# A change to a kernel

A Trainium2 kernel in raw Bass. Each change is traced through the code before it is run; then its result is given, and at the end why.

## The inputs

From the reference program:

~~~python
kernel_name = 'mk_flamingo_gated_d1_seqx_r4_69a3da'
~~~

The reference program's inputs, by name, type and shape:

~~~text
x: float32 [8, 256, 1024]
ctx_4096: float32 [8, 256, 1024]
g_xattn: float32 [1]
g_ffn: float32 [1]
L0_xattn_Wt: float32 [256, 256]
L0_xattn_Wp: float32 [256, 256]
L0_xattn_Wg: float32 [256, 256]
L0_xattn_Wz: float32 [256, 32]
L0_xattn_gn_w: float32 [256]
L0_xattn_gn_b: float32 [256]
L0_ffn_A_w: float32 [512, 1024]
L0_ffn_B_w: float32 [1024, 512]
L0_ffn_Wq_w: float32 [16, 1024]
L0_ffn_keys: float32 [64, 16]
~~~

## The kernel

This version passes the check below. Parts that the changes do not touch are left out, as marked.

~~~python
import concourse.bass as bass
from concourse import mybir
from contextlib import ExitStack
import math
def flamingo_block(nc, x, ctx, xT, cT, wt, wzT, wpT, wg, aT, bT, wq, keysT, norms, out):
    f32 = mybir.dt.float32
    f32r = mybir.dt.float32r
    ALU = mybir.AluOpType
    ACT = mybir.ActivationFunctionType
    NB, T, P, D = x.shape
    C = T * P
    HALF = 512
    NH = D // HALF
    GROUP = 32
    GPT = P // GROUP
    NN = aT.shape[2]
    RD, NE = keysT.shape
    RANK = NN // NE
    KD = D // P
    KN = NN // P
    KH = KD // 2
    ZC = NN + NE
    ZH = ZC // 2
    E0 = ZH // RANK
    E1 = NE - E0
    EPS = 1e-5
    FFN_SCALE = 32 / 16
    TAKEN = -3.0e38
    USES = T * NH
    N_LOTS = KD + KN * NH
    with ExitStack() as stack:
        def sb(name, shape, dt=f32):
            return stack.enter_context(nc.sbuf_tensor(name, shape, dt))
# ... lines 34 to 38 left out
        def sem(name):
            return stack.enter_context(nc.semaphore(name))
        def sems(name, n):
            return [sem(f"{name}{i}") for i in range(n)]
        A_hi, A_lo, A_raw = split("A", [P, KD, ZC])
        with nc.sbuf_tensor("xT_first", [P, KD, C], f32) as xT_first, nc.sbuf_tensor("cT_first", [P, KD, C], f32) as cT_first:
# ... lines 45 to 48 left out
        Wg_sb = sb("Wg_sb", [P, T, C])
        x_sb, c_sb = sb("x_sb", [P, T, D]), [sb(f"c_sb{i}", [P, T, D]) for i in range(2)]
        c_hi, c_lo = sb("c_hi", [P, T, D], f32r), sb("c_lo", [P, T, D], f32r)
        xT_hi, xT_lo, xT_raw = split("xT", [P, KD, C])
        cT_hi, cT_lo, cT_raw = split("cT", [P, KD, C])
        uw = [sb(f"uw{i}", [P, T, D]) for i in range(2)]
        hT_hi, hT_lo = sb("hT_hi", [P, T, KD * P], f32r), sb("hT_lo", [P, T, KD * P], f32r)
        zg_sb = sb("zg_sb", [P, NN])
        zT_hi, zT_lo = sb("zT_hi", [P, T, KN * P], f32r), sb("zT_lo", [P, T, KN * P], f32r)
# ... lines 58 to 63 stand in the diff
        gnw_t, gnb_t = sb("gnw_t", [P, T]), sb("gnb_t", [P, T])
        x_st, x_mv = sb("x_st", [P, T, NH * 6]), sb("x_mv", [P, T, 2])
        x_ve, x_rs, neg_x = sb("x_ve", [P, T]), sb("x_rs", [P, T]), sb("neg_x", [P, T])
        c_sum, beta = sb("c_sum", [P, T]), sb("beta", [P, T])
        u_st, u_mv, neg_u = sb("u_st", [P, T, NH * 6]), sb("u_mv", [P, T, 2]), sb("neg_u", [P, T])
        w_sq, w_ve, w_rs = sb("w_sq", [P, T]), sb("w_ve", [P, T]), sb("w_rs", [P, T])
        u_dev = sb("u_dev", [P, T])
        att_var, va = sb("att_var", [P, 2 * T]), sb("va", [P, 2 * T])
        att, a2 = sb("att", [P, T]), sb("a2", [P, T])
        y_ve, y_rs = sb("y_ve", [P, T]), sb("y_rs", [P, T])
        slope, kappa, kappa0 = sb("slope", [P, T]), sb("kappa", [P, T]), sb("kappa0", [P, T])
# ... lines 75 to 78 left out
        flat0 = uw[0][:, :, :].rearrange("p t d -> p (t d)")
        wt_nat = flat0[:, 0:HALF].rearrange("p (t c) -> p t c", t=T)
# ... lines 81 to 86 stand in the diff
                return A_hi[:, j, 0:NN], A_lo[:, j, 0:NN], A_raw[:, j, 0:NN]
            h, i = divmod(j - KD, KN)
            cols = slice(h * HALF, (h + 1) * HALF)
            return B_hi[:, i, cols], B_lo[:, i, cols], B_raw[:, i, cols]
        z_ps = [stack.enter_context(nc.psum_tensor(f"z_ps{i}", [P, HALF], f32)) for i in range(2)]
        t_ps = [stack.enter_context(nc.psum_tensor(f"t_ps{i}", [P, HALF], f32)) for i in range(2)]
        w_ps = [stack.enter_context(nc.psum_tensor(f"w_ps{i}", [P, HALF], f32)) for i in range(4)]
# ... lines 94 to 106 left out
        pool_set, pool_step, dve_step = sem("pool_set"), sem("pool_step"), sem("dve_step")
# ... lines 108 to 117 left out
        gram_done, cb_done, cb_s, M_fixed, M_hi_s, M_lo_s = (
            sem("gram_done"), sem("cb_done"), sem("cb_s"), sem("M_fixed"), sem("M_hi_s"), sem("M_lo_s"))
        u_done, u_mean, u_copied, u_stats = sem("u_done"), sem("u_mean"), sem("u_copied"), sem("u_stats")
        n_done, mean_sum, mean_read, att_rows, u_rows = (
            sem("n_done"), sem("mean_sum"), sem("mean_read"), sem("att_rows"), sem("u_rows"))
        va_sum, va_read, y_var, y_rstd = sem("va_sum"), sem("va_read"), sem("y_var"), sem("y_rstd")
        w_done, w_squared, w_rstd, kappa_done, res_done = (
            sem("w_done"), sem("w_squared"), sem("w_rstd"), sem("kappa_done"), sem("res_done"))
        hT_done, hT_hi_s, hT_lo_s = sem("hT_done"), sem("hT_hi_s"), sem("hT_lo_s")
        z_done, max_done, exp_done, zg_done = sem("z_done"), sem("max_done"), sem("exp_done"), sem("zg_done")
# ... lines 128 to 133 stand in the diff
        def from_second(n, t):
            return T * (n - 1) + t + 1
        def from_third(n, h):
            return NH * (n - 2) + h + 1
        def per_use(n, k):
            return USES * n + k + 1
        def half_of(h):
            return slice(h * KH, (h + 1) * KH)
        def use(k):
# ... lines 143 to 155 stand in the diff
                for h in range(NH):
                    if n >= 2 and h == 0:
                        sp.wait_ge(gram_done, per_tile(n - 1, T - 1))
                    sp.dma_start(xT_raw[:, half_of(h), :], xT[n][:, half_of(h), :]).then_inc(xT_in[h], 16)
                    sp.dma_start(cT_raw[:, half_of(h), :], cT[n][:, half_of(h), :]).then_inc(cT_in[h], 16)
            def load_first_transposes():
                for h in range(NH):
                    sp.dma_start(xT_first[:, half_of(h), :], xT[0][:, half_of(h), :]).then_inc(first_xT_in[h], 16)
                    sp.dma_start(cT_first[:, half_of(h), :], cT[0][:, half_of(h), :]).then_inc(first_cT_in[h], 16)
            def load_x(n):
                for t in range(T):
                    if n > 0:
                        sp.wait_ge(xt_done, per_tile(n - 1, t))
# ... lines 169 to 175 stand in the diff
                for h in range(NH):
                    cols = slice(h * HALF, (h + 1) * HALF)
                    sp.dma_start(c_sb[0][:, :, cols],
                                 ctx[0].rearrange("t p d -> p t d")[:, :, cols]).then_inc(c_in[h], 16)
            def load_lot(j):
                source = aT[j] if j < KD else bT[(j - KD) % KN][:, (j - KD) // KN * HALF:((j - KD) // KN + 1) * HALF]
                sp.dma_start(lot(j)[2], source).then_inc(lot_in[j], 16)
            def store(n, t):
                sp.wait_ge(out_added, per_use(n, NH * t + NH - 1))
                sp.dma_start(out[n, t], uw[n % 2][:, t, :]).then_inc(stored[t], 16)
# ... lines 186 to 190 left out
            sp.dma_start(Wp_raw[:, :, :], wpT).then_inc(wp_in, 16)
            sp.dma_start(Wg_sb[:, :, :], wg).then_inc(wg_in, 16)
# ... lines 193 to 196 left out
            load_x(1)
            for j in range(KD + KN, N_LOTS):
# ... lines 199 to 212 stand in the diff
                sp.dma_start(out[NB - 1, t][:, cols], uw[(NB - 1) % 2][:, t, cols]).then_inc(stored[t], 16)
            for t in range(T):
                sp.wait_ge(stored[t], 16 * (NB - 1 + NH))
        @block.gpsimd
        def _(pool):
            pool.memset(ident[:, :], 0.0).then_inc(pool_set, 1)
# ... lines 219 to 244 left out
            def cT_low(h, n):
                transposes_low(h, n, cT_hi, cT_lo, cT_raw, cT_hi_s, cT_lo_s)
            def c_low(n):
                for t in range(T):
                    pool.wait_ge(c_hi_s, per_tile(n, t))
                    for cols in pieces():
                        last = pool.tensor_tensor(c_lo[:, t, cols], c_sb[n % 2][:, t, cols],
                                                  c_hi[:, t, cols].bitcast(f32), ALU.subtract)
                    last.then_inc(c_lo_s, 1)
            def x_shift(n):
                pool.wait_ge(beta_done, n + 1)
                for t in range(T):
                    pool.tensor_scalar(x_sb[:, t, :], x_sb[:, t, :], 1.0, beta[:, t:t + 1], ALU.mult,
                                       ALU.add).then_inc(x_shifted, 1)
            def x_add(n):
                for t in range(T):
                    pool.wait_ge(c_scaled, per_tile(n, t))
                    for cols in pieces():
                        last = pool.tensor_tensor(c_sb[n % 2][:, t, cols], c_sb[n % 2][:, t, cols], x_sb[:, t, cols],
                                                  ALU.add)
                    last.then_inc(xt_done, 1)
            def x_root(n):
                pool.wait_ge(x_var, n + 1)
                pool.tensor_tensor(x_rs[:, :], x_ve[:, :], minus_half[:, :], ALU.pow).then_inc(x_rstd, 1)
            def y_root(n):
                pool.wait_ge(y_var, n + 1)
                pool.tensor_tensor(y_rs[:, :], y_ve[:, :], minus_half[:, :], ALU.pow).then_inc(y_rstd, 1)
            def w_root(n):
# ... lines 273 to 278 stand in the diff
            lot_low(0)
            lot_low(1)
            y_root(0)
            pool.wait_ge(w_done, per_tile(0, T - 1))
            for j in range(KH + 1, KD):
# ... lines 284 to 290 left out
            x_root(1)
            x_add(1)
            y_root(1)
            pool.wait_ge(w_done, per_tile(1, T - 1))
            xT_low(0, 2)
            cT_low(0, 2)
# ... lines 297 to 315 stand in the diff
            act.dma_start(wq_sb, wq).then_inc(wq_in, 16)
            act.dma_start(keys_sb, keysT).then_inc(keys_in, 16)
            act.dma_start(norms_sb[:, :], norms).then_inc(norms_in, 16)
            def xT_high(h, n):
                act.wait_ge(xT_in[h], 16 * n)
                act.activation(xT_hi[:, half_of(h), :], xT_raw[:, half_of(h), :], ACT.Copy).then_inc(xT_hi_s, 1)
            def cT_high(h, n):
                act.wait_ge(cT_in[h], 16 * n)
                act.activation(cT_hi[:, half_of(h), :], cT_raw[:, half_of(h), :], ACT.Copy).then_inc(cT_hi_s, 1)
            def c_high(t, n):
                if n == 1:
                    act.wait_ge(c_hi_s, per_tile(0, t))
                    act.wait_ge(cb_done, 1)
                elif n > 1:
                    act.wait_ge(u_done, per_use(n - 1, USES - 1))
                if n == 0:
                    for h in range(NH):
                        act.wait_ge(c_in[h], 16)
                else:
                    act.wait_ge(c_in[n % 2 * T + t], 16 * (n // 2 + 1))
                act.activation(c_hi[:, t, :], c_sb[n % 2][:, t, :], ACT.Copy,
                               accum_out=c_sum[:, t:t + 1]).then_inc(c_hi_s, 1)
            def cb_copy(n):
# ... lines 339 to 345 stand in the diff
                    act.activation(att_var[:, T + t:T + t + 1], u_dev[:, t:t + 1], ACT.Identity, scale=u_dev[:, t:t + 1],
                                   bias=u_mv[:, t, 1:2]).then_inc(u_rows, 1)
            def M_high(n):
                act.wait_ge(x_rstd, n + 1)
                for t in range(T):
                    act.wait_ge(M_fixed, per_tile(n, t))
                    act.activation((M_first if n == 0 else M_hi)[:, t, :], gram_bank(n, t)[:, 0:C], ACT.Copy,
                                   scale=x_rs[:, t:t + 1]).then_inc(M_hi_s, 1)
            def u_copy(n):
                for k in u_uses(n):
                    t, cols = use(k)
                    if k % NH == 0:
                        act.wait_ge(u_mean, u_tile(n, t))
                        if n > 1:
# ... lines 360 to 367 stand in the diff
                    if n > 0:
                        act.wait_ge(w_squared, per_tile(n, t) - 1)
                    act.activation(squares, uw[n % 2][:, t, :], ACT.Square, scale=1.0 / math.sqrt(D),
                                   accum_out=w_sq[:, t:t + 1]).then_inc(w_squared, 1)
            def hT_high(t, n):
                for g in range(2):
                    act.wait_ge(hT_done, per_use(n, 2 * t + g))
                    act.activation(hT_hi[:, t, g * HALF:(g + 1) * HALF], t_ps[g][:, :],
                                   ACT.Copy).then_inc(hT_hi_s, 1)
            def offsets(n):
                act.wait_ge(w_done, per_tile(n, 0))
                for t in range(T):
                    act.activation(kappa0[:, t:t + 1], beta[:, t:t + 1], ACT.Identity, scale=-1.0,
                                   bias=gnb_t[:, t:t + 1]).then_inc(kappa0_done, 1)
                act.wait_ge(kappa0_done, per_tile(n, T - 1))
                for t in range(T):
                    act.activation(kappa[:, t:t + 1], u_dev[:, t:t + 1], ACT.Identity, scale=slope[:, t:t + 1],
                                   bias=kappa0[:, t:t + 1]).then_inc(kappa_done, 1)
            def residual(n):
                act.wait_ge(kappa_done, per_tile(n, T - 1))
                act.wait_ge(w_squared, per_tile(n, T - 1))
                act.wait_ge(hT_done, per_use(n, USES - 1))
                for t in range(T):
                    act.activation(uw[n % 2][:, t, :], uw[n % 2][:, t, :], ACT.Identity,
                                   bias=kappa[:, t:t + 1]).then_inc(res_done, 1)
# ... lines 393 to 401 left out
            def exps(t, n):
                act.wait_ge(max_done, per_tile(n, t))
                act.activation(gate_space(t, n)[0], sc[:, :], ACT.Exp, bias=neg_max[:, 0:1]).then_inc(exp_done, 1)
            def zT_high(t, n):
                act.wait_ge(zT_done, per_tile(n, t))
                act.activation(zT_hi[:, t, :], t_ps[0][:, :], ACT.Copy).then_inc(zT_hi_s, 1)
# ... lines 408 to 450 left out
            residual(0)
            xT_high(0, 2)
            cT_high(0, 2)
            xT_high(1, 2)
            hT_high(0, 1)
            cT_high(1, 2)
# ... lines 457 to 484 stand in the diff
            exps(1, NB - 1)
            zT_high(1, NB - 1)
        @block.vector
        def _(dve):
# ... lines 489 to 498 left out
            def x_plus_ctx(n):
                dve.wait_ge(c_lo_s, from_second(n, T - 1))
                for t in range(T):
                    dve.wait_ge(x_shifted, per_tile(n - 2, t))
                    dve.scalar_tensor_tensor(c_sb[n % 2][:, t, :], c_sb[n % 2][:, t, :], tg[:, 0:1], x_sb[:, t, :],
                                             ALU.mult, ALU.add).then_inc(xt_done, 1)
# ... lines 505 to 515 left out
            def x_stats(n):
                for t in range(T):
                    x_row_stats(t, n)
                x_moments(n)
            def minus_means(n):
                dve.wait_ge(c_hi_s, per_tile(n, T - 1))
                if n > 0:
                    dve.wait_ge(kappa_done, per_tile(n - 1, T - 1))
                dve.scalar_tensor_tensor(beta[:, :], c_sum[:, :], ntg[:, 0:1], x_mv[:, :, 0],
                                         ALU.mult, ALU.subtract).then_inc(beta_done, 1)
            def gram_fix(n):
                dve.wait_ge(cb_s, n + 1)
                settle()
                for t in range(T):
                    dve.wait_ge(gram_done, per_tile(n, t))
                    dve.scalar_tensor_tensor(gram_bank(n, t)[:, 0:C], cb_sb[:, :], neg_x[:, t:t + 1], gram_bank(n, t)[:, 0:C],
                                             ALU.mult, ALU.add).then_inc(M_fixed, 1)
            def M_low(n):
                for t in range(T):
                    dve.wait_ge(M_hi_s, per_tile(n, t))
                    dve.scalar_tensor_tensor(M_lo[:, t, :], gram_bank(n, t)[:, 0:C], x_rs[:, t:t + 1],
                                             M_hi[:, t, :].bitcast(f32), ALU.mult, ALU.subtract).then_inc(M_lo_s, 1)
            def u_statistics(n):
                for t in u_tiles(n):
                    for h in range(NH):
                        k = NH * t + h
                        dve.wait_ge(u_done, u_use(n, k))
                        step(dve.bn_stats(u_st[:, t, 6 * h:6 * h + 6], w_ps[k][:, :]))
                    settle()
                    instruction = dve.bn_aggr(u_mv[:, t, :], u_st[:, t, :])
                    instruction.then_inc(u_stats, 1)
                    dve.wait_ge(u_stats, u_tile(n, t))
                    dve.tensor_scalar(neg_u[:, t:t + 1], u_mv[:, t, 0:1], -1.0, None, ALU.mult).then_inc(u_mean, 1)
            def att_reduce(n):
                dve.wait_ge(n_done, n + 1)
# ... lines 551 to 559 stand in the diff
                dve.tensor_tensor(u_dev[:, :], u_mv[:, :, 0], t_ps[1][:, 0:T], ALU.subtract).then_inc(mean_read, 1)
                if n >= 2:
                    dve.wait_ge(mean_read, n + 1)
                    step(dve.tensor_tensor(a2[:, :], u_dev[:, :], u_dev[:, :], ALU.mult))
                    settle()
                    dve.tensor_tensor(att_var[:, T:2 * T], a2[:, :], u_mv[:, :, 1], ALU.add).then_inc(u_rows, T)
            def slopes(n, meanwhile=None):
                dve.wait_ge(va_sum, n + 1)
                dve.tensor_copy(va[:, :], t_ps[1][:, 0:2 * T]).then_inc(va_read, 1)
# ... lines 569 to 574 left out
                for t in range(T):
                    last = dve.tensor_scalar(y_ve[:, t:t + 1], a2[:, t:t + 1], va[:, T + t:T + t + 1], EPS,
                                             ALU.mult, ALU.add)
                last.then_inc(y_var, 1)
                if meanwhile:
                    meanwhile()
                dve.wait_ge(y_rstd, n + 1)
# ... lines 582 to 592 stand in the diff
                    dve.wait_ge(u_copied, u_use(n, NH * t + NH - 1))
                    dve.wait_ge(xt_done, per_tile(n, t))
                    dve.scalar_tensor_tensor(uw[n % 2][:, t, :], uw[n % 2][:, t, :], slope[:, t:t + 1],
                                             c_sb[n % 2][:, t, :], ALU.mult, ALU.add).then_inc(w_done, 1)
            def hT_low(t, n, halves=range(2)):
                for g in halves:
                    at = (slice(None), t, slice(g * HALF, (g + 1) * HALF))
# ... lines 600 to 605 stand in the diff
                                  ALU.subtract).then_inc(zT_lo_s, 1)
            def gate(t, n):
# ... lines 608 to 623 left out
                step(dve.scalar_tensor_tensor(eg[:, :], sc2[:, :], TAKEN, ex, ALU.is_equal, ALU.mult,
                                              accum_out=g_sum[:, :]))
                settle()
                step(dve.reciprocal(g_rec, g_sum[:, :]))
# ... lines 628 to 637 stand in the diff
                        banks[i][:, 0:k * RANK].rearrange("p (e r) -> p e r", r=RANK), g_scale[:, :],
                        eg[:, e:e + k].unsqueeze(2).to_broadcast([P, k, RANK]), ALU.mult, ALU.mult)
                last.then_inc(zg_done, 1)
            def add_out(k, n):
                t, cols = use(k)
                dve.wait_ge(res_done, per_tile(n, t))
                dve.wait_ge(out_done, per_use(n, k))
# ... lines 645 to 648 left out
            for g in range(GPT):
                rows = slice(g * GROUP, g * GROUP + GROUP)
# ... lines 651 to 698 left out
            slopes(1)
# ... lines 700 to 702 left out
            hT_low(0, 1)
            add_out(2, 0)
# ... lines 705 to 731 stand in the diff
            gate(1, NB - 1)
            add_out(0, NB - 1)
            zT_low(1, NB - 1)
            for k in range(1, USES):
                add_out(k, NB - 1)
        @block.tensor
        def _(pe):
            def whole_gram(n, between={}):
                rows, columns = ((xT_first, cT_first), (xT_raw, cT_raw))[n]
# ... lines 741 to 754 left out
            def gram(n):
                for t in range(T):
                    pe.wait_ge(out_added, per_use(n - 2, t))
                    for k in range(KD):
                        if k % KH == 0 and t == 0:
                            pe.wait_ge(xT_lo_s, from_third(n, k // KH))
                            pe.wait_ge(cT_lo_s, from_third(n, k // KH))
                        for a, c in ((xT_hi, cT_hi), (xT_hi, cT_lo), (xT_lo, cT_hi)):
                            last = pe.matmul(gram_bank(n, t)[:, 0:C], a[:, k, t * P:(t + 1) * P], c[:, k, :],
                                             start=(k == 0 and a is xT_hi and c is cT_hi),
                                             stop=(k == KD - 1 and a is xT_lo))
# ... lines 766 to 775 stand in the diff
                pe.wait_ge(wu_s, 1)
                for k in range(USES):
                    t, cols = use(k)
                    if t == 0:
                        pe.wait_ge(c_in[k], 16)
                    for c in range(T):
                        last = pe.matmul(w_ps[k][:, :], Wu_first[:, c, t * P:(t + 1) * P], c_sb[0][:, c, cols],
                                         start=(c == 0), stop=(c == T - 1))
                    last.then_inc(u_done, 1)
# ... lines 785 to 792 stand in the diff
                    if n == 1:
# ... lines 794 to 799 stand in the diff
                        for w, v in ((Wu_hi, c_hi), (Wu_hi, c_lo), (Wu_lo, c_hi)):
                            last = pe.matmul(w_ps[k][:, :], w[:, c, rows], v[:, c, cols],
                                             start=(c == 0 and w is Wu_hi and v is c_hi),
                                             stop=(c == T - 1 and w is Wu_lo))
                    last.then_inc(u_done, 1)
                    if i in between:
                        between[i]()
            def first_n():
                pe.wait_ge(wp_in, 16)
                pe.wait_ge(M_hi_s, per_tile(0, T - 1))
                for t in range(T):
                    for c in range(T):
                        last = pe.matmul(z_ps[0][:, t * C:(t + 1) * C], Wp_raw[:, c, t * P:(t + 1) * P],
                                         M_first[:, c, :], start=(c == 0), stop=(c == T - 1))
                last.then_inc(n_done, 1)
            def n_product(n):
                pe.wait_ge(M_lo_s, from_second(n, T - 1))
# ... lines 817 to 827 stand in the diff
            def group_means(n):
                pe.wait_ge(u_stats, per_tile(n, T - 1))
                pe.wait_ge(cb_s, n + 1)
                pe.matmul(t_ps[1][:, 0:T], group_mean[:, :], u_mv[:, :, 0], start=True,
                          stop=True).then_inc(mean_sum, 1)
            def group_att_var(n):
                pe.wait_ge(att_rows, per_tile(n, T - 1))
                pe.wait_ge(u_rows, per_tile(n, T - 1))
                pe.matmul(t_ps[1][:, 0:2 * T], group_mean[:, :], att_var[:, :], start=True,
                          stop=True).then_inc(va_sum, 1)
            def hT(t, n):
                for g in range(2):
                    if n == 0 and g == 0:
                        pe.wait_ge(w_half, t + 1)
                    else:
                        pe.wait_ge(w_done, per_tile(n, t))
                    if t > 0:
                        pe.wait_ge(hT_lo_s, per_use(n, g))
                    elif g == 0 and n > 0:
# ... lines 847 to 858 stand in the diff
                    if n == 0 and t == 0 and not low:
                        by_dve = range(2, KH + 1)
                        pe.wait_ge(lot_lo_s if k in by_dve else lot_lo_p,
                                   k - 1 if k in by_dve else k + 1 if k < 2 else k - len(by_dve) + 1)
                    for w in (A_hi,) if low else (A_hi, A_lo):
                        for i in range(2):
                            last = pe.matmul(banks[i][:, 0:ZH], (hT_lo if low else hT_hi)[:, t, k * P:k * P + P],
# ... lines 866 to 869 left out
                last.then_inc(z_done, 1)
            def zT(t, n):
                pe.wait_ge(zg_done, per_tile(n, t))
                if t == 0:
                    pe.wait_ge(hT_lo_s, per_use(n, USES - NH))
# ... lines 875 to 881 stand in the diff
                pe.wait_ge(zT_hi_s, per_tile(n, t))
                if n + 1 < NB:
                    pe.wait_ge(u_copied, u_use(n + 1, k))
                for j in range(KN):
                    if n == 0 and t == 0:
                        pe.wait_ge(lot_lo_p, KH + 1 + KN * k + j + 1)
# ... lines 888 to 894 left out
                for j in range(KN):
                    last = pe.matmul(w_ps[k][:, :], zT_lo[:, t, j * P:(j + 1) * P], B_hi[:, j, cols], start=False,
# ... lines 897 to 931 left out
            group_means(1)
            out_product(0, 0)
            n_product(1)
            zT(1, 0)
            out_product(1, 0, {1: lambda: group_att_var(1)})
# ... lines 937 to 957 stand in the diff
            z_product(1, last_n, {(KD - 2, 0): lambda: zT(0, last_n)})
            out_product(0, last_n)
            out_product(1, last_n, {2: lambda: zT(1, last_n)})
            out_product(2, last_n)
            out_product(3, last_n)
def kernel(**inputs):
    import numpy as np
    import concourse.bacc as bacc
# ... lines 966 to 971 stand in the diff
    wz = np.asarray(inputs["L0_xattn_Wz"])
    wzT = np.zeros((128, 2, 128), np.float32)
# ... lines 974 to 981 left out
    laid = {
        "x": x.reshape(8, 2, 128, 1024),
        "ctx": ctx.reshape(8, 2, 128, 1024),
        "xT": columns(x),
        "cT": columns(ctx),
        "wt": rows(np.asarray(inputs["L0_xattn_Wt"])),
# ... lines 988 to 996 stand in the diff
    nc = bacc.Bacc("TRN2", target_bir_lowering=False, num_devices=1)
    arrays, views = {}, []
    for name in laid:
        a = np.ascontiguousarray(laid[name])
# ... lines 1001 to 1006 left out
~~~

## The check

Each version is built for the chip and then run in the instruction-level simulator with its race detector on. The run must end, and the outputs must be finite and agree with the reference within bounds. A version can fail by a data race, a semaphore race, a deadlock, NaN or inf, wrong values, a read of memory that it has not written, or a refusal by the build. The simulator fills memory that was never written with NaN and refuses most reads of bytes that still belong to an earlier tile.

## Change 1, to the kernel above

~~~diff
--- before.py
+++ after.py
@@ -58,6 +58,8 @@
         M_hi, M_lo = sb("M_hi", [P, T, C], f32r), sb("M_lo", [P, T, C], f32r)
         cb_sb, products = sb("cb_sb", [P, C]), sb("products", [P, T, C])
         stage = sb("stage", [P, D + NE])
+        w_scratch = nc.dram_tensor("w_scratch", (T, P, D), f32).ap()
+        z_scratch = nc.dram_tensor("z_scratch", (T, P, NN), f32).ap()
         ident, group_mean = sb("ident", [P, P]), sb("group_mean", [P, P])
         minus_half, eps = sb("minus_half", [P, T]), sb("eps", [P, T])
         norms_sb, tg, tg2, ntg = sb("norms_sb", [P, 2 + 2 * T]), sb("tg", [P, 2]), sb("tg2", [P, 1]), sb("ntg", [P, 1])
@@ -81,6 +83,7 @@
         wz_sb = flat0[:, HALF:HALF + T * P].rearrange("p (t o) -> p t o", t=T)
         wq_sb, keys_sb = stage[0:RD, 0:D], stage[0:RD, D:D + NE]
         Wu_first = products
+        z_turned = products[:, :, :].rearrange("p t c -> p (t c)")
         M_first = zg_sb[:, :].rearrange("p (t c) -> p t c", t=T)
         def lot(j):
             if j < KD:
@@ -128,6 +131,7 @@
         zT_done, zT_hi_s, zT_lo_s = sem("zT_done"), sem("zT_hi_s"), sem("zT_lo_s")
         out_done, out_added = sem("out_done"), sem("out_added")
         kappa0_done, w_half = sem("kappa0_done"), sem("w_half")
+        w_out, w_back, z_out, z_back = sems("w_out", T), sems("w_back", T), sems("z_out", T), sems("z_back", T)
         block = stack.enter_context(nc.Block())
         def per_tile(n, t):
             return T * n + t + 1
@@ -143,13 +147,23 @@
             t, h = divmod(k, NH)
             return t, slice(h * HALF, (h + 1) * HALF)
         def u_tiles(n):
-            return (1, 0) if n == 1 else range(T)
+            return (1, 0) if n > 0 else range(T)
         def u_uses(n):
             return [NH * t + h for t in u_tiles(n) for h in range(NH)]
         def u_tile(n, t):
             return per_tile(n, list(u_tiles(n)).index(t))
         def u_use(n, k):
             return per_use(n, u_uses(n).index(k))
+        def turned_h(n):
+            return n >= 2
+        def turned_z(t, n):
+            return 1 <= n < NB - 1 and not (t == 1 and n == NB - 2)
+        def n_bank(n):
+            return z_ps[0] if n < 2 else t_ps[0]
+        def cb_bank(n):
+            return t_ps[1] if n < 3 else z_ps[1]
+        def parts(a):
+            return a.rearrange("p (c j) -> p j c", c=P)
         @block.sync
         def _(sp):
             def load_transposes(n):
@@ -169,7 +183,9 @@
                     sp.dma_start(x_sb[:, t, :], x[n, t]).then_inc(x_in[t], 16)
             def load_c(n):
                 for t in range(T):
-                    if n > 1:
+                    if n > 1 and turned_h(n - 2):
+                        sp.wait_ge(hT_done, per_use(n - 2, NH * t + 1))
+                    elif n > 1:
                         sp.wait_ge(w_done, per_tile(n - 2, t))
                     sp.dma_start(c_sb[n % 2][:, t, :], ctx[n, t]).then_inc(c_in[n % 2 * T + t], 16)
             def load_first_c():
@@ -199,14 +215,49 @@
                 load_lot(j)
             load_transposes(1)
             load_c(2)
-            for b in range(NB - 1):
-                if b + 2 < NB:
-                    load_transposes(b + 2)
-                    load_x(b + 2)
-                if b + 3 < NB:
-                    load_c(b + 3)
-                for t in range(T):
-                    store(b, t)
+            def back(scratch, i):
+                return scratch.rearrange("(g r) (i d) -> i r g d", g=4, i=4)[i]
+            def turn_z(t, n):
+                sp.wait_ge(zg_done, per_tile(n, t))
+                sp.dma_start(z_scratch[t], zg_sb[:, :]).then_inc(z_out[t], 16)
+                sp.wait_ge(z_out[t], 16 * n)
+                if t > 0:
+                    sp.wait_ge(zT_done, per_tile(n, t - 1))
+                elif n > 1:
+                    sp.wait_ge(zT_done, per_tile(n - 1, T - 1))
+                for i in range(4):
+                    sp.dma_start(z_turned[32 * i:32 * i + 32, :].rearrange("r (g d) -> r g d", g=4),
+                                 back(z_scratch[t], i)).then_inc(z_back[t], 16)
+            def turn_w(n):
+                for t in range(T):
+                    sp.wait_ge(w_done, per_tile(n, t))
+                    sp.dma_start(w_scratch[t], uw[n % 2][:, t, :]).then_inc(w_out[t], 16)
+                for t in range(T):
+                    sp.wait_ge(w_out[t], 16 * (n - 1))
+                    for i in range(4):
+                        sp.dma_start(c_sb[n % 2][32 * i:32 * i + 32, t, :].rearrange("r (g d) -> r g d", g=4),
+                                     back(w_scratch[t], i)).then_inc(w_back[t], 16)
+            load_transposes(2)
+            load_x(2)
+            load_c(3)
+            for t in range(T):
+                store(0, t)
+            for b in range(1, NB - 1):
+                m = b + 1
+                if b > 1 and m + 1 < NB:
+                    load_x(m + 1)
+                turn_z(0, b)
+                if b == 1:
+                    load_transposes(m + 1)
+                    load_x(m + 1)
+                turn_w(m)
+                if turned_z(1, b):
+                    turn_z(1, b)
+                store(b, 0)
+                if m + 2 < NB:
+                    load_c(m + 2)
+                    load_transposes(m + 2)
+                store(b, 1)
             for k in range(USES):
                 t, cols = use(k)
                 sp.wait_ge(out_added, per_use(NB - 1, k))
@@ -273,6 +324,8 @@
                 pool.wait_ge(w_squared, per_tile(n, T - 1))
                 step(pool.tensor_tensor(w_ve[:, :], w_sq[:, :], eps[:, :], ALU.add))
                 settle()
+                if n > 1:
+                    pool.wait_ge(zg_done, per_tile(n - 1, T - 1))
                 pool.tensor_tensor(w_rs[:, :], w_ve[:, :], minus_half[:, :], ALU.pow).then_inc(w_rstd, 1)
             x_root(0)
             x_add(0)
@@ -297,19 +350,27 @@
             xT_low(1, 2)
             w_root(1)
             cT_low(1, 2)
+            x_root(2)
+            c_low(2)
+            x_shift(2)
             for m in range(2, NB):
-                x_root(m)
-                c_low(m)
-                x_shift(m)
                 if m + 1 < NB:
                     xT_low(0, m + 1)
                     cT_low(0, m + 1)
-                y_root(m)
+                if m == 2:
+                    y_root(m)
                 if m + 1 < NB:
                     xT_low(1, m + 1)
+                    cT_low(1, m + 1)
+                if m > 2:
+                    y_root(m)
+                if m + 1 < NB:
+                    pool.wait_ge(w_done, per_tile(m, T - 1))
+                    c_low(m + 1)
                 w_root(m)
                 if m + 1 < NB:
-                    cT_low(1, m + 1)
+                    x_root(m + 1)
+                    x_shift(m + 1)
         @block.scalar
         def _(act):
             act.dma_start(wz_sb, wzT).then_inc(wz_in, 16)
@@ -339,7 +400,7 @@
                 act.wait_ge(cb_done, n + 1)
                 if n > 0:
                     act.wait_ge(M_fixed, per_tile(n - 1, T - 1))
-                act.activation(cb_sb[:, :], t_ps[1][:, 0:C], ACT.Copy).then_inc(cb_s, 1)
+                act.activation(cb_sb[:, :], cb_bank(n)[:, 0:C], ACT.Copy).then_inc(cb_s, 1)
             def u_variance(n):
                 act.wait_ge(mean_read, n + 1)
                 for t in range(T):
@@ -360,8 +421,8 @@
                             act.wait_ge(stored[t], 16 * (n - 1))
                     act.activation(uw[n % 2][:, t, cols], w_ps[k][:, :], ACT.Identity,
                                    bias=neg_u[:, t:t + 1]).then_inc(u_copied, 1)
-            def w_square(n):
-                for t in range(T):
+            def w_square(n, tiles=range(T)):
+                for t in tiles:
                     act.wait_ge(w_done, per_tile(n, t))
                     unused = (zT_hi, zT_lo)[t][:, :, :].rearrange("p t n -> p (t n)")
                     squares = unused if n == 0 else stage[:, 0:D]
@@ -457,28 +518,44 @@
             w_square(1)
             hT_high(1, 1)
             offsets(1)
+            def transposes_high(n):
+                for h in range(NH):
+                    xT_high(h, n)
+                    cT_high(h, n)
             for b in range(1, NB - 1):
-                m, nn = b + 1, b + 2
-                for t in range(T):
-                    c_high(t, m)
-                residual(b)
-                exps(0, b)
-                cb_copy(m)
-                M_high(m)
+                m = b + 1
+                if b == 1:
+                    for t in range(T):
+                        c_high(t, m)
+                    residual(b)
+                    exps(0, b)
+                    cb_copy(m)
+                    M_high(m)
+                    u_copy(m)
+                    transposes_high(m + 1)
+                else:
+                    if m + 1 < NB:
+                        transposes_high(m + 1)
+                    residual(b)
+                    exps(0, b)
+                    u_copy(m)
+                if m + 1 < NB:
+                    for t in range(T):
+                        c_high(t, m + 1)
                 zT_high(0, b)
+                w_square(m, (0,))
                 exps(1, b)
-                if nn < NB:
-                    xT_high(0, nn)
-                    cT_high(0, nn)
-                u_copy(m)
-                zT_high(1, b)
-                if nn < NB:
-                    xT_high(1, nn)
-                    cT_high(1, nn)
-                w_square(m)
+                w_square(m, (1,))
+                offsets(m)
+                if not turned_z(1, b):
+                    zT_high(1, b)
                 hT_high(0, m)
                 hT_high(1, m)
-                offsets(m)
+                if turned_z(1, b):
+                    zT_high(1, b)
+                if m + 1 < NB:
+                    cb_copy(m + 1)
+                    M_high(m + 1)
             residual(NB - 1)
             exps(0, NB - 1)
             zT_high(0, NB - 1)
@@ -551,9 +628,9 @@
                 if n == 0:
                     dve.wait_ge(wu_lo_s, 1)
                 for t in range(T):
-                    last = dve.tensor_tensor_reduce(out=products[:, t, :], in0=z_ps[0][:, t * C:(t + 1) * C],
-                                                    in1=Wg_sb[:, t, :], scale=1.0, scalar=0.0, op0=ALU.mult,
-                                                    op1=ALU.add, accum_out=att_var[:, t:t + 1])
+                    rows = n_bank(n)[:, t * C:(t + 1) * C]
+                    last = dve.tensor_tensor_reduce(out=rows, in0=rows, in1=Wg_sb[:, t, :], scale=1.0, scalar=0.0,
+                                                    op0=ALU.mult, op1=ALU.add, accum_out=att_var[:, t:t + 1])
                     last.then_inc(att_rows, 1)
             def group_deviation(n):
                 dve.wait_ge(mean_sum, n + 1)
@@ -582,11 +659,11 @@
                 step(dve.tensor_tensor(slope[:, :], att[:, :], y_rs[:, :], ALU.mult))
                 settle()
             def first_w(k):
-                t, cols = use(k)
-                dve.wait_ge(u_copied, per_use(0, k))
+                t, g = divmod(k, NH)
+                rows, sums = (parts(a[0][:, t, :])[:, g * KH:(g + 1) * KH, :] for a in (uw, c_sb))
+                dve.wait_ge(u_copied, per_use(0, NH * t + NH - 1))
                 dve.wait_ge(xt_done, per_tile(0, t))
-                dve.scalar_tensor_tensor(uw[0][:, t, cols], uw[0][:, t, cols], slope[:, t:t + 1],
-                                         c_sb[0][:, t, cols], ALU.mult, ALU.add).then_inc(
+                dve.scalar_tensor_tensor(rows, rows, slope[:, t:t + 1], sums, ALU.mult, ALU.add).then_inc(
                                              w_done if k % NH == NH - 1 else w_half, 1)
             def w_tiles(n):
                 for t in range(T):
@@ -600,6 +677,28 @@
                     dve.wait_ge(hT_hi_s, per_use(n, 2 * t + g))
                     dve.tensor_tensor(hT_lo[at], t_ps[g][:, :], hT_hi[at].bitcast(f32),
                                       ALU.subtract).then_inc(hT_lo_s, 1)
+            def hT_turn(t, n):
+                dve.wait_ge(w_back[t], 64 * (n - 1))
+                rows = c_sb[n % 2][:, t, :].rearrange("p (g c j) -> p g j c", g=4, c=32)
+                for g in range(NH):
+                    if t > 0:
+                        dve.wait_ge(hT_lo_s, per_use(n, g))
+                    elif g == 0:
+                        dve.wait_ge(zT_lo_s, per_tile(n - 1, 0 if turned_z(1, n - 1) else T - 1))
+                    else:
+                        dve.wait_ge(va_read, n + 1)
+                    dve.transpose(t_ps[g][:, :].rearrange("p (j g r) -> p g j r", j=4, g=4),
+                                  rows[:, :, g * 4:g * 4 + 4, :]).then_inc(hT_done, 1)
+                hT_low(t, n)
+            def zT_turn(t, n):
+                dve.wait_ge(z_back[t], 64 * n)
+                if t == 0:
+                    dve.wait_ge(att_rows, per_tile(n + 1, T - 1))
+                else:
+                    dve.wait_ge(hT_lo_s, per_use(n + 1, USES - 1))
+                dve.transpose(t_ps[0][:, :].rearrange("p (j g r) -> p g j r", j=4, g=4),
+                              z_turned.rearrange("p (g c j) -> p g j c", g=4, c=32)).then_inc(zT_done, 1)
+                zT_low(t, n)
             def zT_low(t, n):
                 dve.wait_ge(zT_hi_s, per_tile(n, t))
                 dve.tensor_tensor(zT_lo[:, t, :], t_ps[0][:, :], zT_hi[:, t, :].bitcast(f32),
@@ -628,10 +727,11 @@
                 settle()
                 step(dve.tensor_scalar(g_scale[:, :], g_rec, w_rs[:, t:t + 1], None, ALU.mult))
                 settle()
-                if t > 0:
-                    dve.wait_ge(zT_done, per_tile(n, t - 1))
-                elif n > 0:
-                    dve.wait_ge(zT_done, per_tile(n - 1, T - 1))
+                before = (t - 1, n) if t > 0 else (T - 1, n - 1)
+                if turned_z(*before):
+                    dve.wait_ge(z_out[before[0]], 16 * before[1])
+                elif before[1] >= 0:
+                    dve.wait_ge(zT_done, per_tile(before[1], before[0]))
                 for i, (e, k) in enumerate(((0, E0), (E0, E1))):
                     last = dve.scalar_tensor_tensor(
                         zg_sb[:, e * RANK:(e + k) * RANK].rearrange("p (e r) -> p e r", r=RANK),
@@ -705,27 +805,39 @@
             add_out(3, 0)
             x_stats(2)
             hT_low(1, 1)
+            minus_means(2)
             for b in range(1, NB - 1):
                 m = b + 1
-                if m > 2:
-                    x_stats(m)
-                minus_means(m)
-                gate(0, b)
-                gram_fix(m)
-                M_low(m)
-                zT_low(0, b)
-                x_plus_ctx(m)
-                gate(1, b)
-                u_statistics(m)
+                if b == 1:
+                    gate(0, b)
+                    gram_fix(m)
+                    M_low(m)
+                    u_statistics(m)
+                    x_plus_ctx(m)
+                else:
+                    x_plus_ctx(m)
+                    gate(0, b)
+                    u_statistics(m)
                 att_reduce(m)
                 group_deviation(m)
-                slopes(m, lambda: zT_low(1, b))
+                slopes(m, lambda: zT_turn(0, b))
                 w_tiles(m)
+                gate(1, b)
                 add_out(0, b)
+                if m + 1 < NB:
+                    x_stats(m + 1)
+                    minus_means(m + 1)
+                if not turned_z(1, b):
+                    zT_low(1, b)
                 add_out(1, b)
-                hT_low(0, m)
+                hT_turn(0, m)
+                hT_turn(1, m)
+                if turned_z(1, b):
+                    zT_turn(1, b)
+                if m + 1 < NB:
+                    gram_fix(m + 1)
+                    M_low(m + 1)
                 add_out(2, b)
-                hT_low(1, m)
                 add_out(3, b)
             gate(0, NB - 1)
             zT_low(0, NB - 1)
@@ -766,10 +878,12 @@
                     last.then_inc(gram_done, 1)
             def ctx_sums(n):
                 pe.wait_ge(c_hi_s, per_tile(n, T - 1))
-                if n > 0:
+                if n >= 3:
+                    pe.wait_ge(zg_done, per_tile(n - 2, T - 1))
+                elif n > 0:
                     pe.wait_ge(hT_lo_s, per_use(n - 1, USES - 1))
                 for t in range(T):
-                    last = pe.transpose(t_ps[1][:, t * P:(t + 1) * P], c_sum[:, t:t + 1].to_broadcast([P, P]),
+                    last = pe.transpose(cb_bank(n)[:, t * P:(t + 1) * P], c_sum[:, t:t + 1].to_broadcast([P, P]),
                                         ident[:, :])
                 last.then_inc(cb_done, 1)
             def first_u():
@@ -785,8 +899,6 @@
             def u_product(n, between={}):
                 if n == 1:
                     pe.wait_ge(wu_lo_s, 1)
-                else:
-                    pe.wait_ge(M_lo_s, from_second(n, T - 1))
                 for i, k in enumerate(u_uses(n)):
                     t, cols = use(k)
                     rows = slice(t * P, t * P + P)
@@ -794,6 +906,8 @@
                         pe.wait_ge(u_copied, u_use(0, k))
                     elif k >= T:
                         pe.wait_ge(out_added, per_use(n - 2, k))
+                    else:
+                        pe.wait_ge(M_lo_s, from_second(n, k))
                     for c in range(T):
                         if i == 0:
                             pe.wait_ge(c_lo_s, from_second(n, c))
@@ -817,11 +931,12 @@
                 if n == 1:
                     pe.wait_ge(wp_lo_s, 1)
                 else:
-                    pe.wait_ge(zg_done, per_tile(n - 1, T - 1))
+                    pe.wait_ge(hT_lo_s, per_use(n - 1, USES - 1))
+                    pe.wait_ge(zT_lo_s, per_tile(n - 2, T - 1))
                 for t in range(T):
                     for c in range(T):
                         for w, v in ((Wp_hi, M_hi), (Wp_hi, M_lo), (Wp_lo, M_hi)):
-                            last = pe.matmul(z_ps[0][:, t * C:(t + 1) * C], w[:, c, t * P:(t + 1) * P], v[:, c, :],
+                            last = pe.matmul(n_bank(n)[:, t * C:(t + 1) * C], w[:, c, t * P:(t + 1) * P], v[:, c, :],
                                              start=(c == 0 and w is Wp_hi and v is M_hi),
                                              stop=(c == T - 1 and w is Wp_lo))
                 last.then_inc(n_done, 1)
@@ -847,12 +962,16 @@
                         pe.wait_ge(zT_lo_s, per_tile(n - 1, T - 1))
                     elif g == 1:
                         pe.wait_ge(va_read, n + 1)
+                    rows = parts(uw[n % 2][:, t, :])
                     for k in range(4):
-                        d = (4 * g + k) * P
-                        last = pe.transpose(t_ps[g][:, k * P:k * P + P], uw[n % 2][:, t, d:d + P], ident[:, :])
+                        last = pe.transpose(t_ps[g][:, k * P:k * P + P], rows[:, 4 * g + k, :], ident[:, :])
                     last.then_inc(hT_done, 1)
             def z_product(t, n, between={}):
                 banks = z_banks(t, n)
+                if t > 0 and 0 < n < NB - 1:
+                    pe.wait_ge(zg_done, per_tile(n, t - 1))
+                if t == 0 and 2 <= n < NB - 1:
+                    pe.wait_ge(cb_s, n + 2)
                 for k, low in ((g * KH + i, low) for g in range(2) for low in range(2) for i in range(KH)):
                     if k % KH == 0:
                         pe.wait_ge(hT_lo_s if low else hT_hi_s, per_use(n, 2 * t + k // KH))
@@ -875,7 +994,7 @@
                 else:
                     pe.wait_ge(zT_lo_s, per_tile(n, t - 1))
                 for k in range(KN):
-                    last = pe.transpose(t_ps[0][:, k * P:k * P + P], zg_sb[:, k * P:k * P + P], ident[:, :])
+                    last = pe.transpose(t_ps[0][:, k * P:k * P + P], parts(zg_sb[:, :])[:, k, :], ident[:, :])
                 last.then_inc(zT_done, 1)
             def out_product(k, n, between={}):
                 t, cols = use(k)
@@ -937,21 +1056,23 @@
             out_product(2, 0)
             hT(0, 1)
             out_product(3, 0)
+            z_product(0, 1, {(KH - 1, 0): lambda: hT(1, 1)})
+            gram(2)
+            ctx_sums(2)
             for b in range(1, NB - 1):
                 m = b + 1
-                z_product(0, b, {(KH - 1, 0): lambda: hT(1, 1)} if b == 1 else {})
-                gram(m)
-                ctx_sums(m)
-                zT(0, b)
-                z_product(1, b)
+                if b > 1:
+                    z_product(0, b)
                 u_product(m)
                 n_product(m)
-                zT(1, b)
-                group_means(m)
-                out_product(0, b, {2: lambda: group_att_var(m)})
-                out_product(1, b)
-                out_product(2, b, {2: lambda: hT(0, m)})
-                out_product(3, b, {2: lambda: hT(1, m)})
+                z_product(1, b, {(0, 0): lambda: group_means(m), (1, 1): lambda: group_att_var(m)})
+                out_product(0, b)
+                out_product(1, b, {} if turned_z(1, b) else {2: lambda: zT(1, b)})
+                if m + 1 < NB:
+                    gram(m + 1)
+                    ctx_sums(m + 1)
+                out_product(2, b)
+                out_product(3, b)
             last_n = NB - 1
             z_product(0, last_n)
             pe.wait_ge(out_added, per_use(last_n - 1, USES - 1))
@@ -966,6 +1087,8 @@
     from concourse.bass_utils import run_bass_kernel_spmd
     def rows(a):
         return a.reshape(2, 128, -1).transpose(1, 0, 2)
+    def blocks(a):
+        return a.reshape(128, a.shape[0] // 128, -1).transpose(1, 0, 2)
     def columns(a):
         return a.transpose(0, 2, 1).reshape(a.shape[0], 8, 128, 256).transpose(0, 2, 1, 3)
     x, ctx = np.asarray(inputs["x"]), np.asarray(inputs["ctx_4096"])
@@ -988,9 +1111,9 @@
         "wzT": wzT,
         "wpT": rows(np.asarray(inputs["L0_xattn_Wp"]).T),
         "wg": rows(np.asarray(inputs["L0_xattn_Wg"])),
-        "aT": np.asarray(inputs["L0_ffn_A_w"]).T.reshape(8, 128, 512),
-        "bT": np.asarray(inputs["L0_ffn_B_w"]).T.reshape(4, 128, 1024),
-        "wq": np.asarray(inputs["L0_ffn_Wq_w"]),
+        "aT": blocks(np.asarray(inputs["L0_ffn_A_w"]).T),
+        "bT": blocks(np.asarray(inputs["L0_ffn_B_w"]).T),
+        "wq": blocks(np.asarray(inputs["L0_ffn_Wq_w"]).T).reshape(1024, 16).T,
         "keysT": np.asarray(inputs["L0_ffn_keys"]).T,
         "norms": norms,
     }
~~~

### Trace

1. Hunks, with NB=8, T=2, D=1024, NN=512, KD=8, KH=4, USES=4:
- New DRAM `w_scratch`, `z_scratch`; `z_turned` aliases `products`; 8 new DMA semaphores.
- `u_tiles` is (1,0) for all n>0; helpers `turned_h`, `turned_z`, `n_bank`, `cb_bank`, `parts`.
- SP: `load_c` waits `hT_done`; `turn_z`, `turn_w` go out to DRAM and back; loop reordered.
- Pool: `w_root` waits `zg_done`; loop reordered.
- ACT: `cb_copy` reads `cb_bank`; `w_square` per tile; loop reordered.
- DVE: `att_reduce` in place in PSUM; `first_w` strided; `hT_turn`, `zT_turn` with `dve.transpose` into `t_ps`; `gate` waits `z_out`; loop reordered.
- PE: banks and waits of `ctx_sums`, `u_product`, `n_product`, `z_product`; strided transposes; loop reordered.
- Host: `blocks` on `aT`, `bT`, `wq`.

2. Layout. `parts` gives feature c·8+j, so block k, row c holds feature 8c+k; `blocks(a)[k,c] = a[8c+k]` matches, as does 4c+j for `bT` and column 128k+c for `wq`. After `back`, partition 32i+r holds token 32g+r, feature 256i+d, with d=8c+j. A 32×32 block transpose puts this at partition 32i+c, column (j,g,r). The feature is 8(32i+c)+j and the token 32g+r, the same as the PE path. For z: 128i+4c+j = 4(32i+c)+j. The layouts agree.

3. Operands. The Trainium skill, VectorE: DVE Perf Modes, describes this transpose as independent 32×32 blocks and lists SBUF as its destination. The Trainium skill, PSUM — Partial Sum Buffer, lets VectorE write 4-byte elements to PSUM and take one PSUM tensor input. The write is fp32, both sides are [128,4,4,32], and `att_reduce` has one PSUM input. Whether the builder takes a PSUM destination for this instruction, the Trainium skill does not say; the point stays open. SBUF-side DMA patterns take partitions from dim 0 only.

4. DMA counts. `turned_z(0,n)` holds for n=1..6 and `turned_z(1,n)` for n=1..5, so `z_out[t]`=16n and `z_back[t]`=64n. `turn_w` runs n=2..7, giving 16(n−1) and 64(n−1). Each `*_back` wait covers all four DMAs. The next set is issued only after `zg_done` or `w_done` of the next block, which DVE raises after that wait.

5. Reuse of turned buffers.
- `w_scratch[t]`: `w_done(n+1)` follows `hT_turn(t,n)`, which waited `w_back`.
- `c_sb[n%2]` is overwritten after `w_done(n,t)`, its last reader; `load_c(n+2)` waits `hT_done` at `per_use(n, 2t+1)`.
- `residual(n)` rewrites `uw` after `hT_done(n,3)`, which follows `w_back` and so `w_out`.
- `z_turned`: the first fill follows `zg_done(1,0)`, after `u_product(1)` waited `wu_lo_s`; later fills wait `zT_done` of the previous tile.
- `zg_sb` in `gate`: (0,1) waits `zT_done(0,1)`; (1,6) waits `z_out[0]`≥96; (0,7) waits `zT_done` of PE's `zT(1,6)`.

6. Do the two sources of `zT_done` and `hT_done` interleave? `zT_turn(0,1)` waits `att_rows(2)`, after `n_product(2)` waited `zT_lo_s per_tile(0,1)`. `zT(1,6)` waits `zT_lo_s(6,0)`. `hT_turn(0,2)` comes after `hT_low(1,1)`. Each count has one possible source.

7. Bank `t_ps[0]` per trip: `n_product(m)`, `att_reduce`, `zT_turn(0,b)` (waits `att_rows`), `hT_turn(0,m)` (waits `zT_lo_s(b,0)`, or `(6,1)` at b=6), `hT_turn(1,m)` (waits `hT_lo_s(m,0)`), `zT_turn(1,b)` (waits `hT_lo_s(m,3)`), then `n_product(m+1)` (waits `hT_lo_s(m,3)` and `zT_lo_s(b,1)`). `zT(0,7)` waits `hT_lo_s(7,2)`. In `n_product` each column group opens with `start` and ends before the next opens, so DVE writes leave no stale-bit effect.

8. Bank `t_ps[1]`: `group_means(m)` follows `n_product(m)`'s `hT_lo_s` wait and waits `cb_s`; `group_att_var` waits `u_rows`, after `mean_read`; `hT_turn(0,m)` g=1 waits `va_read`, `hT_turn(1,m)` g=1 waits `hT_lo_s`.

9. Banks `z_ps`. `z_banks` and `gram_bank` are left out; only the printed waits are tested. `ctx_sums(b+2)` waits `zg_done(b,1)`; `z_product(0,b+1)` waits `cb_s`≥b+3, which is `cb_copy(b+2)`. `z_product(1,b)` waits `zg_done(b,0)`. `z_product(0,7)` follows `zT(1,6)`, which waited `zg_done(6,1)`. In `u_product`, k=2,3 wait `out_added(n−2,k)` and k=0,1 wait `M_lo_s from_second(n,k)`, replacing the removed wait tile by tile.

10. Small tiles. `c_high(m+1)` rewrites `c_sum` after `u_copy(m)`, which waited `u_mean`, raised after `minus_means(m)`; `cb_copy(m)` is earlier on ACT. `minus_means(m+1)` waits `kappa_done(m)`, and `x_plus_ctx(m)` waited `x_shifted`, so `beta` is free. `w_rs` is guarded by the new `zg_done` wait. `gate_space` is left out, so its relation to `stage` and `products` is not traced.

11. Is there a cycle at b=1? ACT `c_high(2)` releases DVE `minus_means(2)`; `gate(0,1)` needs `exps(0,1)`, behind `residual(1)`, which needs PE `hT(1,1)` inside `z_product(0,1)`. SP `turn_z(0,1)` then issues `load_transposes(3)` after `gram_done(2)`; ACT `transposes_high(3)` follows `u_copy(2)`; Pool reaches `y_root(2)`. `load_x(3)` needs `x_plus_ctx(2)`, which precedes `att_reduce`. Every wait points backward.

12. Middle trip. `y_root(m)` sits behind the lows of m+1, which need `load_transposes(m+1)` from SP trip b−1. That needs `hT_done(m−1)` for the preceding `load_c`, and `gram(m)`, which needs `add_out(0..1,b−1)`, issued before `hT_turn`. `minus_means(m+1)` needs `offsets(m)`, behind `exps(1,b)` and `w_square(m,1)`, both fed before it on DVE. `turn_w(m)` precedes `turn_z(1,b)` on SP, matching the DVE order. At b=6, `zT(1,6)`, `zT_high(1,6)` and `zT_low(1,6)` all come before `hT_turn(0,7)`. Loads cover x, c and transposes 2..7 once each.

13. `first_w`. It waits `u_copied` for both halves. Half g=0 writes j=0..3 and raises `w_half`; PE `hT` g=0 reads j=0..3 while DVE writes j=4..7. The elements interleave in the row but no byte is shared, and g=1 waits `w_done`.

14. Weighing. No printed line shows an unordered access, an ambiguous count, a cycle or a layout mismatch. The riskiest new access is DVE's write of `t_ps[0]` in `zT_turn(0,b)`, closed by `dve.wait_ge(att_rows, per_tile(n + 1, T - 1))`. The open items are the builder's acceptance of the transpose into PSUM and the unprinted `z_banks`, `gram_bank` and `gate_space`. The forecast is a pass, with a refusal by the build as the next most likely result.

Verdict before the run: it passes the check (chance of passing: 60 in 100).

### Result

The version passed the check.

## Why change 1 passed

A near version failed with a data race:

~~~text
RaceCondition: Single-core race (core 0)
WRITE(w_rs) without proper synchronization with prior op READ(w_rs) which is DVE instruction #180, but this WRITE is only synchronized with DVE instructions through #174.
Prior Instruction I-1520 : DVE TensorScalarPtr wait:S[dve_step]>=79 out=[dt.float32@g_scale_set:[[1, 128], [1, 1]]] in=[dt.float32@z_ps1_set+352:[[512, 128], [1, 1]], dt.float32@w_rs_set+1:[[2, 128], [1, 1]]] op0=AluOpType.mult reverse0=False op1=AluOpType.bypass reverse1=False apply_transpose=False is_tensor_scalar_addr=False is_scalar_tensor_tensor=False is_tensor_tensor_scan=False negate_second_output=False  update:S[dve_step]++1
[cut]
~~~

From that version to this one:

~~~diff
--- before.py
+++ after.py
@@ -325,4 +325,6 @@
                 step(pool.tensor_tensor(w_ve[:, :], w_sq[:, :], eps[:, :], ALU.add))
                 settle()
+                if n > 1:
+                    pool.wait_ge(zg_done, per_tile(n - 1, T - 1))
                 pool.tensor_tensor(w_rs[:, :], w_ve[:, :], minus_half[:, :], ALU.pow).then_inc(w_rstd, 1)
             x_root(0)
@@ -680,4 +682,10 @@
                 rows = c_sb[n % 2][:, t, :].rearrange("p (g c j) -> p g j c", g=4, c=32)
                 for g in range(NH):
+                    if t > 0:
+                        dve.wait_ge(hT_lo_s, per_use(n, g))
+                    elif g == 0:
+                        dve.wait_ge(zT_lo_s, per_tile(n - 1, 0 if turned_z(1, n - 1) else T - 1))
+                    else:
+                        dve.wait_ge(va_read, n + 1)
                     dve.transpose(t_ps[g][:, :].rearrange("p (j g r) -> p g j r", j=4, g=4),
                                   rows[:, :, g * 4:g * 4 + 4, :]).then_inc(hT_done, 1)
@@ -685,4 +693,8 @@
             def zT_turn(t, n):
                 dve.wait_ge(z_back[t], 64 * n)
+                if t == 0:
+                    dve.wait_ge(att_rows, per_tile(n + 1, T - 1))
+                else:
+                    dve.wait_ge(hT_lo_s, per_use(n + 1, USES - 1))
                 dve.transpose(t_ps[0][:, :].rearrange("p (j g r) -> p g j r", j=4, g=4),
                               z_turned.rearrange("p (g c j) -> p g j c", g=4, c=32)).then_inc(zT_done, 1)
~~~

The most fragile place is `w_rs`, one tile written by Pool in `w_root(n)` and read by DVE in `gate(t, n-1)`. The Pool write waits `w_squared` at `per_tile(n, T - 1)`, which follows `w_done` from `w_tiles(n)`. In the old loop both gates of block b came before `w_tiles(m)` on DVE, so that chain also covered the read. The change puts `gate(1, b)` after `w_tiles(m)`, and the chain no longer covers it.

The line that keeps it right is `pool.wait_ge(zg_done, per_tile(n - 1, T - 1))`. For n=2 it asks for 4, the increment at the end of `gate(1, 1)`, which comes after the `g_scale` instruction and its `settle()`.

The near version lacks that wait. It also lacks the DVE waits before the transposes in `hT_turn` and `zT_turn`; those guard `t_ps`, which the message does not name. Its message names a write of `w_rs` against a DVE read with `out=g_scale` and scalar `w_rs_set+1`, which is `w_rs[:, t:t + 1]` at t=1. The writer is not printed; `w_root` is the only printed writer of `w_rs`. The rule is the message's: a write must be synchronized with the earlier read, and this one covered DVE only through #174 of #180. The Trainium skill, Trainium Architecture — The Big Picture, says the engines are ordered only by semaphores. On a chip, Pool could replace the scale before the `g_scale` instruction of `gate(1, b)` reads it (not run).

The build accepted `dve.transpose` into `t_ps`; the simulator pass settles nothing about the chip.

The trace in hindsight. Step 10 decided it: "`w_rs` is guarded by the new `zg_done` wait", stated without the count or the moved `gate(1, b)`.

Step 14 ranked the `t_ps[0]` write riskiest; the near run failed first on `w_rs`.

The result settles step 3's doubt: the builder takes the PSUM destination. Steps 9 and 10 left `z_banks`, `gram_bank` and `gate_space` untraced, being left out; the run showed no race there.

To carry over. When a reordering moves a reader past the instruction whose semaphore releases the next writer, as `gate(1, b)` moved past `w_tiles(m)`, list every single-buffered tile that reader uses and check that each writer waits on an increment raised after the read.
